# Two-layer language-model tower: token mixing, causal attention and expert routing

A Trainium2 kernel in raw Bass, and a series of changes to it. Each change is traced through the code, then its result is given.

Each iteration `i` of the main loop runs three stages on different sequences: the token layer (`tok`) on sequence `i`, the attention layer (`att`) on `i - 1`, and the output projection and expert routing (`routed`) on `i - 2`. The tensor, vector and scalar engines walk the same 48 slots, and each in a slot calls `core("tok", i, n)`, then `core("att", i, n - ATT_SLOT)`, then the blocks named for that slot. The tensor engine fills a ring of 20 places in `bank[0]` and `bank[1]` with scores and turned maxima, and the vector engine reads them; `bank[2]` to `bank[4]` carry turned scores and contexts, and `bank[5]` to `bank[7]` are shared by the loop's projections and its other transposes. Inside the loop nothing but counted semaphores orders the engines: `count` and `run_count` turn an iteration and a position into the number of increments to await, with each `"tok"` run counted ahead of the `"att"` run of its iteration.

## The inputs

The reference program's inputs, by name, type and shape:

~~~text
x: int32 [16, 256]
L0_tok_emb: float32 [8000, 256]
L0_tok_w_o: float32 [256, 256]
L0_tok_w1: float32 [256, 1024]
L0_tok_b1: float32 [1024]
L0_tok_w2: float32 [1024, 256]
L0_tok_b2: float32 [256]
L0_tok_gamma1: float32 [256]
L0_tok_beta1: float32 [256]
L0_tok_gamma2: float32 [256]
L0_tok_beta2: float32 [256]
L0_attn_WQ: float32 [256, 256]
L0_attn_bQ: float32 [256]
L0_attn_WK: float32 [256, 256]
L0_attn_bK: float32 [256]
L0_attn_WV: float32 [256, 256]
L0_attn_bV: float32 [256]
L0_attn_WO: float32 [16, 256]
L0_attn_bO: float32 [256]
L0_ffn_Wg: float32 [256, 8]
L0_ffn_W1: float32 [8, 256, 1024]
L0_ffn_b1: float32 [8, 1024]
L0_ffn_W2: float32 [8, 1024, 256]
L0_ffn_b2: float32 [8, 256]
~~~

## The kernel

This version passes the check below. Parts that the changes do not touch are left out, as marked.

~~~python
from contextlib import ExitStack
import concourse.bass as bass
from concourse import mybir
P = 128
ALU = mybir.AluOpType
ACT = mybir.ActivationFunctionType
F32 = mybir.dt.float32
F32R = mybir.dt.float32r
BF16 = mybir.dt.bfloat16
I32 = mybir.dt.int32
AX_X = mybir.AxisListType.X
EPS = 1e-5
MASKED = -400000.0
ROW_EXTRA = 4
DMA = 16
NEWTON = 3
SLOTS = 48
ATT_SLOT = 21
RING = [("S", 0), ("S", 1), ("S", 2), ("S", 3), ("S", 4), ("S", 5), ("M", 0), ("S", 6), ("S", 7), ("S", 8), ("S", 9),
        ("M", 1), ("S", 10), ("S", 11), ("S", 12), ("S", 13), ("M", 2), ("S", 14), ("S", 15), ("M", 3)]
RING_SLOT = [*range(19), 20]
TURNED_SLOT = [7, 8, 9, 10, 12, 13, 14, 15, 17, 18, 19, 20, 21, 22, 23, 24]
VALUE_SLOT = [12, 17, 22, 26]
ATT_BANK, ATT_LEFT = [7, 5, 6, 7, 5, 6, 7, 5], [0, 0, 0, 1, 2, 3, 4, 5]
TOK_BANK, TOK_LEFT = [7, 6, 7, 7, 7, 6, 7, 5], [0, 0, 1, 3, 4, 2, 5, 0]
ATT_TURN_SLOT = [16, 17, 18, 19, 20, 21, 22, 23]
TOK_TURN_SLOT = [33, 35, 37, 42, 44, 45, 46, 47]
DOWN_SLOT = [0, 1, 4, 5]
UP = [(39, 6), (41, 5), (43, 6), (45, 5)]
STEADY_VECTOR = 82
STEADY_POOL = 3
def lm_tower_kernel(nc, x, emb, w_o, w1, b1, w2, b2, gamma1, beta1, gamma2, beta2,
                    WQ, bQ, WK, bK, WV, bV, WO, bO, Wg, mW1, mb1, mW2, mb2, out):
    B, S = x.shape
    V, D = emb.shape
    F = w1.shape[1]
    E, _, MF = mW1.shape
    HD = WO.shape[0]
    H = D // HD
    T = S // P
    C2 = D // P
    NF = F // P
    N = B * S
    CAP = -(-N // E)
    CT = CAP // P
    G = H // 4
    NB = H // 2
    ROW = D + ROW_EXTRA
    NT = N // P
    NR = len(RING)
    assert (T, C2, NF, HD, CT, G) == (2, 2, 8, 16, 4, 4) and MF == F and B >= 4
    NOWHERE = 1 << 20
    SCALE = float(HD) ** -0.5
    slots_dram = nc.dram_tensor("expert_slots", [E * CAP, ROW], F32).ap()
    with ExitStack() as ctx:
        def sb(name, shape, dt=F32):
            return ctx.enter_context(nc.sbuf_tensor(name, shape, dt))
        def sem(name):
            return ctx.enter_context(nc.semaphore(name))
        bank = [ctx.enter_context(nc.psum_tensor(f"bank{k}", [P, 512], F32))[:] for k in range(8)]
# ... lines 61 to 81 left out
        ROWS = dict(gamma1=0, beta1=1, b2=2, gamma2=3, beta2=4, bV=5, bO=6, bQ=7, bK=8)
# ... lines 83 to 98 left out
        QS = {s: sb(f"QS_{s}", [P, NB, S], F32R) for s in ("tok", "att")}
        KS = {s: sb(f"KS_{s}", [P, NB, 2, S], F32R) for s in ("tok", "att")}
# ... lines 101 to 104 left out
        CU = sb("CU", [P, G, S])
# ... lines 106 to 119 left out
        NORMS = ("x1", "y", "h1", "h2")
# ... lines 121 to 165 left out
        ring_filled = sem("ring_filled")
        ring_read = sem("ring_read")
        neg_ready = sem("neg_ready")
        scores = sem("scores")
# ... lines 170 to 236 left out
        def after(eng, semaphore, value):
            if not isinstance(value, int) or value > 0:
                eng.wait_ge(semaphore, value)
        def after_apart(eng, semaphore, value):
            if not isinstance(value, int) or value > 0:
                eng.wait_ge(semaphore, value)
                eng.sem_inc(passed, 1)
        def count(i, lag, per, c):
            return i * per + (c - lag * per)
        def run_count(s, i, per, c):
            if isinstance(i, int) and i in (0, B):
                return (2 * i - (i == B)) * per + c
            return i * (2 * per) + ((-1 if s == "tok" else 0) * per + c)
        def first_run(i, per, c):
            return run_count("att" if isinstance(i, int) and i == B else "tok", i, per, c)
        def active(i, steady):
            return (True, True, True) if steady else (i < B, 1 <= i <= B, 2 <= i)
        def iterations(eng, body):
            for i in (0, 1):
                body(i, active(i, False))
            with eng.Fori(2, B, 1) as i:
                body(i, active(i, True))
            for i in (B, B + 1):
                body(i, active(i, False))
        block = ctx.enter_context(nc.Block())
        N_LOADS = 20
# ... lines 263 to 265 left out
            def load(dst, src):
                sp.dma_start(dst, src).then_inc(loaded, DMA)
# ... lines 268 to 282 left out
            def iteration(i, on):
                if on[2]:
                    after(sp, h2_ready, count(i, 2, 1, 1))
                    sp.dma_start(out_rows[:, bass.ds(count(i, 2, T, 0), T), :], h2row[:, :, 0:D]).then_inc(out_stored, DMA)
# ... lines 287 to 303 left out
        def _(pool):
# ... lines 305 to 339 left out
            def link(ins, i):
                ins.then_inc(pool_step, 1)
                steps[1] += 1
                after_apart(pool, pool_step, i * steps[0] + steps[1])
            def gather(i, now):
                link(pool.tensor_copy(gidx[:], idx_all[:, bass.ds(i * T, T)]), now)
                for t in range(T):
                    pool.indirect_dma_start(xg[:, t, :], None, emb, bass.IndirectOffsetOnAxis(gidx[:, t:t + 1], 0)
                                            ).then_inc(gathered, DMA)
            def take_values(i):
                after_apart(pool, gathered, count(i, 0, T * DMA, T * DMA))
                pool.tensor_copy(values["tok"][:, :, :, 0:HD],
                                 xg[:].rearrange("p t (h d) -> p t h d", h=H)).then_inc(values_ready["tok"], 1)
# ... lines 353 to 361 left out
            def iteration(i, on):
                tok, att, routed = on
                at_start = steps[1]
                if tok:
# ... lines 366 to 368 left out
                if att:
                    if routed:
                        after_apart(pool, h2_ready, count(i, 2, 1, 1))
                    after_apart(pool, h1_ready, count(i, 1, 1, 1))
# ... lines 373 to 375 left out
                if tok:
# ... lines 377 to 384 left out
                    ins.then_inc(x1b_ready, 1)
                if routed:
                    link(pool.tensor_scalar(tokid[:], tokid[:], float(S), None, ALU.add), i)
                    after_apart(pool, scattered, count(i, 2, T * DMA, DMA))
# ... lines 389 to 419 left out
        def _(act):
            def core(s, i, n):
                if n in TURNED_SLOT:
                    h = TURNED_SLOT.index(n)
                    g, r = h // 4, h % 4
                    after(act, scores, run_count(s, i, H, h + 1))
                    after(act, ctx_done, run_count(s, i, G, g - 1))
                    a = 0 if s == "tok" else P
                    act.activation(prob[:, g % 2, r, a:], bank[2 + h % 2][:, a:], ACT.Exp,
                                   scale=SCALE).then_inc(probs, 1)
                if n in VALUE_SLOT:
                    g = VALUE_SLOT.index(n)
                    after(act, ctx_done, run_count(s, i, G, g + 1))
                    if g == 0:
                        if s == "tok":
                            after(act, ctx_turned["att"], count(i, 2, T, T))
                        elif i < B if isinstance(i, int) else True:
                            after(act, ctx_turned["tok"], count(i, 0, T, T))
                    act.activation(CU[:, g, :], bank[4][:, 0:S], ACT.Copy).then_inc(ctx_copied, 1)
# ... lines 439 to 448 left out
            def apply(k, dst, src):
                for t in range(T):
                    ins = act.activation(dst[:, t, :], src[:, t, :], ACT.Identity,
                                         bias=shift[k][:, t:t + 1], scale=rstd[k][:, t:t + 1])
                return ins
            def leave(dst, k):
                return act.activation(dst, bank[k].rearrange("p (c q) -> p c q", c=C2), ACT.Copy)
            def relu(i, pair_of, k):
                after(act, up_done, count(i, 0, NF // 2, pair_of + 1))
                for f in (2 * pair_of, 2 * pair_of + 1):
                    ins = act.activation(hid[:, f, 0:S], bank[k][:, (f % 2) * S:(f % 2 + 1) * S],
                                         ACT.Relu, bias=b1_sb[:, f:f + 1])
                ins.then_inc(relu_act, 1)
            def repeat(parts, places, who):
                flat = parts[:].rearrange("p t b l w -> p (t b) l w")
                for src, dst in places:
                    ins = act.activation(flat[:, :, dst, :], flat[:, :, src, :], ACT.Copy)
                ins.then_inc(who, 1)
# ... lines 467 to 472 left out
            def iteration(i, on):
                tok, att, routed = on
                for n in range(SLOTS):
                    if tok:
                        core("tok", i, n)
                    if att:
                        core("att", i, n - ATT_SLOT)
                    if n == 11 and att:
                        after(act, h1_stats, count(i, 1, 1, 1))
# ... lines 482 to 491 left out
                    if n in ATT_TURN_SLOT and att:
                        m = ATT_TURN_SLOT.index(n)
                        stack("att", i - 1, m, ATT_BANK[m])
                    if n == 24 and routed:
                        after(act, z_turned, count(i, 2, 1, 1))
                        act.activation(zT[:], bank[6][0:HD, 0:S], ACT.Copy).then_inc(zT_ready, 1)
                    if n == 31 and tok:
                        after(act, ctxnT_turned, count(i, 0, 1, 1))
                        leave(ctxnT, 7).then_inc(ctxnT_ready, 1)
                    if n == 28 and routed:
                        after(act, h2_stats, count(i, 2, 1, 1))
                        apply("h2", normed_h2, h2row[:, :, 0:D]).then_inc(h2_normed, 1)
                    if n == 32 and tok:
                        after(act, x_split, count(i, 0, 1, 2))
                        repeat(xq_parts, ((1, 4), (2, 3), (1, 0)), x_parts)
                    if n == 32 and routed:
                        after(act, h2_turned, count(i, 2, 1, 1))
                        leave(h2T, 6).then_inc(h2T_ready, 1)
                    if n == 35 and tok:
                        after(act, x1_stats, count(i, 0, 1, 1))
                        after(act, x1b_ready, i)
                        apply("x1", normed, resid).then_inc(x1_normed, 1)
                    if n == 37 and routed:
                        after(act, shifted, count(i, 2, 1, 1))
                        act.activation(lexp[:], lsh[:], ACT.Exp).then_inc(exped, 1)
# ... lines 517 to 525 left out
                    if n in TOK_TURN_SLOT and tok:
                        m = TOK_TURN_SLOT.index(n)
                        stack("tok", i + 1, m, TOK_BANK[m])
            iterations(act, iteration)
# ... lines 530 to 536 left out
        def _(dve):
            done = [0]
            def const(ins):
                ins.then_inc(vec_const, 1)
                done[0] += 1
                dve.wait_ge(vec_const, done[0])
# ... lines 543 to 560 left out
            def link(ins, apart=False):
                ins.then_inc(vector_step, 1)
                links[2] += 1
                (after_apart if apart else after)(dve, vector_step, links[0] * links[1] + links[2])
            def newton(k):
                link(dve.scalar_tensor_tensor(out=corr[:], in0=rstd[k][:], scalar=-0.5, in1=rstd[k][:],
                                              op0=ALU.mult, op1=ALU.mult))
                link(dve.tensor_tensor(corr[:], corr[:], var[:], ALU.mult))
                link(dve.scalar_tensor_tensor(out=rstd[k][:], in0=corr[:], scalar=1.5, in1=rstd[k][:],
                                              op0=ALU.add, op1=ALU.mult))
            def moments(k, src):
                for t in range(T):
                    ins = dve.bn_stats(stats[:, t, :], src[:, t, 0:D])
                link(ins, apart=True)
                for t in range(T):
                    ins = dve.bn_aggr(mv[k][:, t, :], stats[:, t, :])
                link(ins)
                link(dve.tensor_scalar(var[:], mv[k][:, :, 1], EPS, None, ALU.add))
                link(dve.tensor_scalar(halved[:], var[:].bitcast(I32), 1, None, ALU.logical_shift_right))
                link(dve.tensor_scalar(rstd[k][:].bitcast(I32), halved[:], -1.0, float(0x5F3759DF), ALU.mult, ALU.add))
            def deviation(k):
                for _ in range(NEWTON):
                    newton(k)
                return dve.scalar_tensor_tensor(out=shift[k][:], in0=mv[k][:, :, 0], scalar=-1.0, in1=rstd[k][:],
                                                op0=ALU.mult, op1=ALU.mult)
            def core(s, i, n):
                if n not in RING_SLOT:
                    return
                n = RING_SLOT.index(n)
                kind, index = RING[n]
                filled = run_count(s, i, NR, n + 1)
                after(dve, ring_filled, filled)
                if kind == "M":
                    dve.tensor_copy(negmaxT[0:4, index, :], bank[n % 2][0:4, 0:S]).then_inc(ring_read, 1)
                    return
                h = index
                if s == "tok":
                    src, dst = bank[n % 2].rearrange("p (t k) -> p t k", t=T), blockmax[:, 0:T, h]
                else:
                    src, dst = bank[n % 2][:, 0:3 * P].rearrange("p (b k) -> p b k", b=3), blockmax[:, :, h]
                dve.tensor_reduce(dst, src, AX_X, ALU.max).then_inc(ring_read, 1)
                if h % 4 == 3:
                    after(dve, ring_read, filled)
                    heads = slice(h - 3, h + 1)
                    if s == "att":
                        link(dve.tensor_tensor(blockmax[:, 1, heads], blockmax[:, 1, heads],
                                               blockmax[:, 2, heads], ALU.max))
                    dve.tensor_scalar(negmax[:, :, heads], blockmax[:, 0:T, heads], -1.0, None,
                                      ALU.mult).then_inc(neg_ready, 1)
            def normalise_ctx(s, i, lag, banks):
                for t in range(T):
                    after(dve, ctx_turned[s], count(i, lag, T, t + 1))
                    tile = bank[banks[t]].rearrange("p (h w) -> p h w", w=32)
                    link(dve.reciprocal(recip[:, t, :], tile[:, :, HD]))
                    dve.tensor_tensor(ctxn[:, t], tile[:, :, 0:HD],
                                      recip[:, t, :].rearrange("p (h a) -> p h a", a=1).to_broadcast([P, H, HD]),
                                      ALU.mult).then_inc(ctx_normed[s], 1)
            def split(dst, src, who):
                a = 1 if dst is xq_parts else 0
                flat, src = dst[:].rearrange("p t b l w -> p (t b) l w"), src[:].rearrange("p t (b w) -> p (t b) w", b=NB)
                link(dve.tensor_copy(flat[:, :, a, :], src))
                dve.tensor_tensor(flat[:, :, a + 1, :], src, flat[:, :, a, :].bitcast(F32),
                                  ALU.subtract).then_inc(who, 1)
            def biased(k, bias):
                return (bank[k].rearrange("p (t d) -> p t d", t=T),
                        rows[:, ROWS[bias]:ROWS[bias] + 1, :].to_broadcast([P, T, D]))
            def relu(i, pair_of, k):
                after(dve, up_done, count(i, 0, NF // 2, pair_of + 1))
                for f in (2 * pair_of, 2 * pair_of + 1):
                    ins = dve.tensor_scalar(hid[:, f, 0:S], bank[k][:, (f % 2) * S:(f % 2 + 1) * S],
                                            b1_sb[:, f:f + 1], 0.0, ALU.add, ALU.max)
                ins.then_inc(relu_dve, 1)
            def spread(stat):
                return stat[:].rearrange("p (t a) -> p t a", a=1).to_broadcast([P, T, E])
            def iteration(i, on):
                tok, att, routed = on
                links[0] = i
                at_start = links[2]
                for n in range(SLOTS):
                    if tok:
                        core("tok", i, n)
                    if att:
                        core("att", i, n - ATT_SLOT)
                    if n == 2 and routed:
                        normalise_ctx("att", i, 2, (5, 6))
                        after(dve, ctx_normed["att"], count(i, 2, T, T))
# ... lines 647 to 660 left out
                    if n == 8 and att:
                        if routed:
                            after(dve, h1b_ready, count(i, 2, 1, 1))
                            after(dve, h1_normed, count(i, 2, 1, 1))
                        for t in range(T):
                            ins = dve.scalar_tensor_tensor(out=scaled_y[:, t, :], in0=resid[:, t, :],
                                                           scalar=mv["y"][:, t, 0:1], in1=rows[:, ROWS["gamma2"], :],
                                                           op0=ALU.subtract, op1=ALU.mult)
                        link(ins)
                        for t in range(T):
                            ins = dve.scalar_tensor_tensor(out=h1[:, t, :], in0=scaled_y[:, t, :],
                                                           scalar=rstd["y"][:, t:t + 1], in1=rows[:, ROWS["beta2"], :],
                                                           op0=ALU.mult, op1=ALU.add)
                        ins.then_inc(h1_ready, 1)
                    if n == 9 and att:
                        after(dve, h1_ready, count(i, 1, 1, 1))
                        moments("h1", h1)
                    if n == 10 and att:
                        deviation("h1").then_inc(h1_stats, 1)
                    if n == 13 and att:
                        after(dve, q_proj, count(i, 1, 1, 1))
                        after(dve, turned["tok"], count(i, 0, 2 * G, 2 * G))
                        dve.tensor_tensor(unsplit[:], *biased(7, "bQ"), ALU.add).then_inc(q_ready, 1)
                        after(dve, q_ready, count(i, 1, 1, 1))
                        split(xq_parts, unsplit, q_split)
                    if n == 14 and att:
                        after(dve, k_proj, count(i, 1, 1, 1))
                        after(dve, q_split, count(i, 1, 1, 1))
                        after(dve, turned["att"], count(i, 1, 2 * G, 0))
                        dve.tensor_tensor(unsplit[:], *biased(5, "bK"), ALU.add).then_inc(k_ready, 1)
                        after(dve, k_ready, count(i, 1, 1, 1))
                        split(k_parts, unsplit, k_split)
                    if n == 15 and att:
                        after(dve, v_proj, count(i, 1, 1, 1))
                        after(dve, ctx_done, first_run(i, G, 0))
                        for t in range(T):
                            ins = dve.tensor_tensor(values["att"][:, t, :, 0:HD],
                                                    bank[6][:, t * D:(t + 1) * D].rearrange("p (h d) -> p h d", h=H),
                                                    rows[:, ROWS["bV"], :].rearrange("p (h d) -> p h d", h=H), ALU.add)
                        ins.then_inc(values_ready["att"], 1)
                    if n == 26 and routed:
                        after(dve, z_out, count(i, 2, 1, 1))
                        after(dve, h1b_ready, count(i, 2, 1, 1))
                        after(dve, out_stored, count(i, 2, DMA, DMA))
                        after(dve, scattered, count(i, 2, T * DMA, DMA))
                        dve.tensor_tensor(h2row[:, :, 0:D], bank[7].rearrange("p (t d) -> p t d", t=T), h1b[:],
                                          ALU.add).then_inc(h2_ready, 1)
                        after(dve, h2_ready, count(i, 2, 1, 1))
                        moments("h2", h2row)
                    if n == 27 and routed:
                        deviation("h2").then_inc(h2_stats, 1)
                        dve.tensor_copy(h2row[:, :, D + 2], mv["h2"][:, :, 0])
                        dve.tensor_copy(h2row[:, :, D + 3], rstd["h2"][:])
                    if n == 29 and tok:
                        normalise_ctx("tok", i, 0, (5, 6))
                    if n == 31 and tok:
                        after(dve, gathered, count(i, 0, T * DMA, 2 * T * DMA))
                        if att:
                            after(dve, turned["att"], count(i, 1, 2 * G, 2 * G))
                        split(xq_parts, xg, x_split)
                    if n == 33 and tok:
                        after(dve, attn_out, count(i, 0, 1, 1))
                        for t in range(T):
                            ins = dve.tensor_tensor(resid[:, t, :].rearrange("p (h d) -> p h d", h=H),
                                                    bank[5][:, t * D:(t + 1) * D].rearrange("p (h d) -> p h d", h=H),
                                                    values["tok"][:, t, :, 0:HD], ALU.add)
                        ins.then_inc(x_added, 1)
                        after(dve, x_added, count(i, 0, 1, 1))
                        moments("x1", resid)
                    if n == 34 and tok:
                        deviation("x1").then_inc(x1_stats, 1)
                    if n == 36 and routed:
                        after(dve, logits, count(i, 2, 1, 1))
                        dve.tensor_copy(lg[:], bank[5][:, 0:T * E].rearrange("p (t e) -> p t e", t=T)
                                        ).then_inc(logits_read, 1)
                        after(dve, logits_read, count(i, 2, 1, 1))
                        link(dve.tensor_reduce(lmax[:], lg[:], AX_X, ALU.max))
                        dve.tensor_tensor(lsh[:], lg[:], spread(lmax), ALU.subtract).then_inc(shifted, 1)
                        link(dve.tensor_tensor(eq[:], lg[:], spread(lmax), ALU.is_equal))
                        link(dve.tensor_tensor(eqr[:], eq[:], rev[:], ALU.mult))
                        link(dve.tensor_reduce(first[:], eqr[:], AX_X, ALU.max))
                        link(dve.tensor_tensor(onehot[:], eqr[:], spread(first), ALU.is_equal))
                        dve.tensor_copy(onehotb[:], onehot[:]).then_inc(onehot_ready, 1)
                    if n == 38 and routed:
                        after(dve, exped, count(i, 2, 1, 1))
                        link(dve.tensor_reduce(lsum[:], lexp[:], AX_X, ALU.add))
                        dve.reciprocal(h2row[:, :, D], lsum[:])
                    if n == 41 and routed:
                        after(dve, ranked, count(i, 2, 1, 1))
                        link(dve.tensor_tensor(posr[:], bank[7][:, 0:T * E].rearrange("p (t e) -> p t e", t=T),
                                               counts[:].rearrange("p (a e) -> p a e", a=1).to_broadcast([P, T, E]),
                                               ALU.add))
                        dve.tensor_tensor(counts[:], counts[:], bank[7][:, T * E:T * E + E],
                                          ALU.add).then_inc(ranks_read, 1)
                        link(dve.tensor_tensor(sel[:], onehot[:], posr[:], ALU.mult))
                        link(dve.tensor_reduce(locf[:], sel[:], AX_X, ALU.add))
                        dve.tensor_scalar(over[:], locf[:], float(CAP), float(NOWHERE), ALU.is_ge, ALU.mult)
                        link(dve.tensor_tensor(sel[:], onehot[:], ebase[:], ALU.mult))
                        link(dve.tensor_reduce(slotf[:], sel[:], AX_X, ALU.add))
                        link(dve.tensor_tensor(slotf[:], slotf[:], locf[:], ALU.add))
                        link(dve.tensor_tensor(slotf[:], slotf[:], over[:], ALU.add))
                        dve.tensor_copy(sloti[:], slotf[:]).then_inc(slot_ready, 1)
                    for pair_of in (1, 3):
                        if n == UP[pair_of][0] + 1 and tok:
                            relu(i, pair_of, UP[pair_of][1])
                return links[2] - at_start
            links[0] = 0
# ... lines 768 to 801 left out
        def _(pe):
            def turn(k, tile, who):
                for c in range(C2):
                    for t in range(T):
                        ins = pe.transpose(bank[k][:, c * S + t * P:c * S + (t + 1) * P],
                                           tile[:, t, c * P:(c + 1) * P], ident[:])
                ins.then_inc(who, 1)
            def project(k, srcT, w, who):
                for t in range(T):
                    for c in range(C2):
                        ins = pe.matmul(bank[k][:, t * D:(t + 1) * D], srcT[:, c, t * P:(t + 1) * P], w[:, c, :],
                                        start=(c == 0), stop=(c == C2 - 1))
                ins.then_inc(who, 1)
            def turn_ctx(s, banks, who):
                for t in range(T):
                    for g in range(G):
                        ins = pe.transpose(bank[banks[t]][:, g * P:(g + 1) * P], CU[:, g, t * P:(t + 1) * P], ident[:])
                    ins.then_inc(who, 1)
            def turn_parts(s, i, m, k, left):
                if left:
                    after(pe, stacked[s], count(i, 0, 2 * G, left))
                parts = xq_parts if s == "tok" or m % 2 else k_parts
                for b in range(2):
                    block_of = 2 * (m // 2) + b
                    for t in range(T):
                        first_place = 1 if parts is xq_parts and m % 2 == 0 else 0
                        src = parts[:, t, block_of, first_place:first_place + 4, :].rearrange("p l w -> p (l w)")
                        ins = pe.transpose(bank[k][:, b * S + t * P:b * S + (t + 1) * P].bitcast(F32R), src, identr[:])
                ins.then_inc(turned[s], 1)
            def core(s, i, n):
                causal = s == "att"
                seq = i - 1 if causal else i
                if n in RING_SLOT:
                    place = RING_SLOT.index(n)
                    kind, index = RING[place]
                    tile = bank[place % 2]
                    after(pe, ring_read, run_count(s, i, NR, place - 1))
                    if kind == "S":
                        h = index
                        after(pe, stacked[s], count(seq, 0, 2 * G, 2 * (h // 4) + 2))
                        for t in range(T):
                            col, keys = (t * P, (t + 1) * P) if causal else (t * S, S)
                            ins = pe.matmul(tile[:, col:col + keys], QS[s][:, h // 2, t * P:(t + 1) * P],
                                            KS[s][:, h // 2, h % 2, 0:keys], start=True, stop=not causal)
                            if causal:
                                d = col + t * P
                                ins = pe.matmul(tile[:, d:d + P], identb[:], maskq[:], start=False, stop=True)
                    else:
                        after(pe, neg_ready, run_count(s, i, G, index + 1))
                        for t in range(T):
                            ins = pe.transpose(tile[0:4, t * P:(t + 1) * P], negmax[:, t, 4 * index:4 * index + 4],
                                               ident[:])
                    ins.then_inc(ring_filled, 1)
                if n in TURNED_SLOT:
                    h = TURNED_SLOT.index(n)
                    g, r = h // 4, h % 4
                    tile = bank[2 + h % 2]
                    after(pe, ring_read, run_count(s, i, NR, RING.index(("M", g)) + 1))
                    after(pe, probs, run_count(s, i, H, h - 1))
                    pe.matmul(tile.rearrange("p (k q) -> p k q", k=T), identr[:, r:r + 1].to_broadcast([P, P]),
                              negmaxT[:, g:g + 1, :].to_broadcast([P, T, S]), start=True, stop=False,
                              skip_group_check=True)
                    for kt in range(T):
                        q0 = kt * P if causal else 0
                        col = (T - 1 - kt) * S + q0 if causal else kt * S
                        ins = pe.matmul(tile[:, col:col + S - q0], KS[s][:, h // 2, h % 2, kt * P:(kt + 1) * P],
                                        QS[s][:, h // 2, q0:S], start=False, stop=not causal, skip_group_check=True)
                        if causal:
                            ins = pe.matmul(tile[:, col:col + P], identb[:], maskk[:], start=False, stop=True,
                                            skip_group_check=True)
                    ins.then_inc(scores, 1)
                if n in VALUE_SLOT:
                    g = VALUE_SLOT.index(n)
                    after(pe, values_ready[s], count(seq, 0, 1, 1))
                    after(pe, probs, run_count(s, i, H, 4 * g + 4))
                    after(pe, ctx_copied, run_count(s, i, G, g))
                    for kt in range(T):
                        q0 = kt * P if causal else 0
                        col = (T - 1 - kt) * S + q0 if causal else kt * S
                        for r in range(4):
                            ins = pe.matmul(bank[4][32 * r:32 * r + 32, q0:S], values[s][:, kt, 4 * g + r, :],
                                            prob[:, g % 2, r, col:col + S - q0],
                                            start=(kt == 0), stop=(kt == T - 1), skip_group_check=True)
                    ins.then_inc(ctx_done, 1)
# ... lines 886 to 892 left out
            def iteration(i, on):
                tok, att, routed = on
                for n in range(SLOTS):
                    if tok:
                        core("tok", i, n)
                    if att:
                        core("att", i, n - ATT_SLOT)
                    if n == 0 and att:
                        after(pe, stacked["tok"], 2 * G * (B + 1) if not tok else count(i, 0, 2 * G, 2 * G))
                    if n in DOWN_SLOT and att:
                        t, half = divmod(DOWN_SLOT.index(n), 2)
                        if t and routed:
                            after(pe, ctx_normed["att"], count(i, 2, T, 1))
                        for f in range(half * NF // 2, (half + 1) * NF // 2):
                            if t == 0:
                                after(pe, relu_dve if f // 2 % 2 else relu_act, count(i, 1, 2, f // 4 + 1))
                            ins = pe.matmul(bank[(7, 5)[t]][:, 0:D], hid[:, f, t * P:(t + 1) * P], w2_sb[:, f, :],
                                            start=(f == 0), stop=(f == NF - 1))
                        if half:
                            ins.then_inc(down_done, 1)
                    if n == 1 and routed:
                        after(pe, ctx_copied, run_count("att", i - 1, G, G))
                        turn_ctx("att", (5, 6), ctx_turned["att"])
                    if n == 12 and att:
                        if routed:
                            after(pe, ctx_normed["att"], count(i, 2, T, T))
                        after(pe, h1_normed, count(i, 1, 1, 1))
                        turn(6, normed_h1, h1_turned)
                    if n == 13 and att:
                        after(pe, h1T_ready, count(i, 1, 1, 1))
                        project(7, h1T, wq_sb, q_proj)
                    if n == 14 and att:
                        project(5, h1T, wk_sb, k_proj)
                    if n == 15 and att:
                        project(6, h1T, wv_sb, v_proj)
                    if n in ATT_TURN_SLOT and att:
                        m = ATT_TURN_SLOT.index(n)
                        if m == 0:
                            after(pe, k_parted, count(i, 1, 1, 1))
                        if m == 1:
                            after(pe, q_parted, count(i, 1, 1, 1))
                        if m == 2:
                            after(pe, values_ready["att"], count(i, 1, 1, 1))
                        turn_parts("att", i - 1, m, ATT_BANK[m], ATT_LEFT[m])
                    if n == 24 and routed:
                        if att:
                            after(pe, stacked["att"], count(i, 1, 2 * G, 6))
                        after(pe, z_ready, count(i, 2, 1, 1))
                        for t in range(T):
                            ins = pe.transpose(bank[6][0:HD, t * P:(t + 1) * P], zsum[:, t, :], ident[:])
                        ins.then_inc(z_turned, 1)
                    if n == 25 and routed:
                        if att:
                            after(pe, stacked["att"], count(i, 1, 2 * G, 7))
                        else:
                            after(pe, ranks_read, count(i, 3, 1, 1))
                        after(pe, zT_ready, count(i, 2, 1, 1))
                        for t in range(T):
                            ins = pe.matmul(bank[7][:, t * D:(t + 1) * D], zT[:, t * P:(t + 1) * P], wo_sb[:],
                                            start=True, stop=True)
                        ins.then_inc(z_out, 1)
                    if n == 28 and tok:
                        after(pe, ctx_copied, run_count("tok", i, G, G))
                        if att:
                            after(pe, stacked["att"], count(i, 1, 2 * G, 2 * G))
                        else:
                            after(pe, stacked["tok"], count(i, 0, 2 * G, 2 * G))
                        turn_ctx("tok", (5, 6), ctx_turned["tok"])
                    if n == 31 and tok:
                        after(pe, ctx_normed["tok"], count(i, 0, T, T))
                        if routed:
                            after(pe, h2_ready, count(i, 2, 1, 1))
                        turn(7, ctxn[:].rearrange("p t h d -> p t (h d)"), ctxnT_turned)
                    if n == 32 and tok:
                        after(pe, ctxnT_ready, count(i, 0, 1, 1))
                        project(5, ctxnT, w_o_sb, attn_out)
                    if n == 31 and routed:
                        after(pe, h2_normed, count(i, 2, 1, 1))
                        turn(6, normed_h2, h2_turned)
                    if n == 35 and routed:
                        after(pe, h2T_ready, count(i, 2, 1, 1))
                        if tok:
                            after(pe, x_added, count(i, 0, 1, 1))
                        for t in range(T):
                            for c in range(C2):
                                ins = pe.matmul(bank[5][:, t * E:(t + 1) * E], h2T[:, c, t * P:(t + 1) * P],
                                                wg_sb[:, c, :], start=(c == 0), stop=(c == C2 - 1))
                        ins.then_inc(logits, 1)
                    if n in TOK_TURN_SLOT and tok:
                        m = TOK_TURN_SLOT.index(n)
                        if m == 0:
                            after(pe, x_parts, count(i, 0, 1, 2))
                        if m == 3 and routed:
                            after(pe, ranks_read, count(i, 2, 1, 1))
                        if m == 5:
                            after(pe, relu_act, count(i, 0, 2, 2))
                        if m == 7:
                            after(pe, relu_dve, count(i, 0, 2, 2))
                        turn_parts("tok", i + 1, m, TOK_BANK[m], TOK_LEFT[m])
                    if n == 37 and tok:
                        if routed:
                            after(pe, logits_read, count(i, 2, 1, 1))
                        after(pe, x1_normed, count(i, 0, 1, 1))
                        turn(5, normed, x1_turned)
                    for pair_of, (slot, k) in enumerate(UP):
                        if n == slot and tok:
                            if pair_of == 0:
                                after(pe, x1T_ready, count(i, 0, 1, 1))
                                after(pe, stacked["tok"], count(i, 0, 2 * G, 2 * G + 2))
                            if pair_of == 2:
                                after(pe, relu_act, count(i, 0, 2, 1))
                            if pair_of == 3:
                                after(pe, relu_dve, count(i, 0, 2, 1))
                            for f in (2 * pair_of, 2 * pair_of + 1):
                                for c in range(C2):
                                    ins = pe.matmul(bank[k][:, (f % 2) * S:(f % 2 + 1) * S],
                                                    w1_sb[:, c, f * P:(f + 1) * P], x1T[:, c, :],
                                                    start=(c == 0), stop=(c == C2 - 1))
                            ins.then_inc(up_done, 1)
                    if n == 40 and routed:
                        after(pe, onehot_ready, count(i, 2, 1, 1))
                        if tok:
                            after(pe, stacked["tok"], count(i, 0, 2 * G, 2 * G + 3))
                        pe.matmul(bank[7][:, 0:E], before[:], onehotb[:, 0, :], start=True, stop=True)
                        pe.matmul(bank[7][:, E:2 * E], before[:], onehotb[:, 1, :], start=True, stop=False)
                        pe.matmul(bank[7][:, E:2 * E], onesb[:], onehotb[:, 0, :], start=False, stop=True)
                        pe.matmul(bank[7][:, 2 * E:3 * E], onesb[:], onehotb[:, 0, :], start=True, stop=False)
                        pe.matmul(bank[7][:, 2 * E:3 * E], onesb[:], onehotb[:, 1, :], start=False, stop=True
                                  ).then_inc(ranked, 1)
            iterations(pe, iteration)
            with pe.Fori(0, E // 2, 1) as j:
                for k in range(2):
                    e = j * 2 + k
                    pe.wait_ge(e_normed, e + 1)
                    for c in range(C2):
                        for t in range(CT):
                            ins = pe.transpose(bank[c][:, t * P:(t + 1) * P], xen[:, t, c * P:(c + 1) * P], ident[:])
                    ins.then_inc(e_turned, 1)
                    pe.wait_ge(eT_ready, e + 1)
# ... lines 1032 to 1048 left out
_INS = ["x", "L0_tok_emb", "L0_tok_w_o", "L0_tok_w1", "L0_tok_b1", "L0_tok_w2", "L0_tok_b2", "L0_tok_gamma1",
# ... lines 1050 to 1052 left out
_OUTS = [((16, 256, 256), "float32")]
def kernel(**inputs):
# ... lines 1055 to 1060 left out
    for name in _INS:
        a = _np.ascontiguousarray(inputs[name])
        arrays[f"in_{name}_dram"] = a
        args.append(nc.dram_tensor(f"in_{name}_dram", a.shape, _mybir.dt.from_np(a.dtype), kind="ExternalInput").ap())
    for i, (shape, dtype) in enumerate(_OUTS):
        dt = _mybir.dt.from_np(_np.dtype(dtype))
        args.append(nc.dram_tensor(f"out_{i}_dram", shape, dt, kind="ExternalOutput").ap())
# ... lines 1068 to 1071 left out
~~~

## The check

Each version is built for the chip and then run in the instruction-level simulator with its race detector on. The run must end, and the outputs must be finite and agree with the reference within bounds. A version can fail by a data race (a PSUM bank conflict among them), a semaphore race, a deadlock, NaN or inf, wrong values, a read of memory that it has not written, or a refusal by the build. The simulator fills memory that was never written with NaN and refuses most reads of bytes that still belong to an earlier tile.

## Change 1, to the kernel above

~~~diff
--- before.py
+++ after.py
@@ -727,9 +727,9 @@
                         ins.then_inc(x_added, 1)
                         after(dve, x_added, count(i, 0, 1, 1))
                         moments("x1", resid)
-                    if n == 34 and tok:
+                    if n == 33 and tok:
                         deviation("x1").then_inc(x1_stats, 1)
-                    if n == 36 and routed:
+                    if n == 35 and routed:
                         after(dve, logits, count(i, 2, 1, 1))
                         dve.tensor_copy(lg[:], bank[5][:, 0:T * E].rearrange("p (t e) -> p t e", t=T)
                                         ).then_inc(logits_read, 1)
@@ -741,11 +741,11 @@
                         link(dve.tensor_reduce(first[:], eqr[:], AX_X, ALU.max))
                         link(dve.tensor_tensor(onehot[:], eqr[:], spread(first), ALU.is_equal))
                         dve.tensor_copy(onehotb[:], onehot[:]).then_inc(onehot_ready, 1)
-                    if n == 38 and routed:
+                    if n == 37 and routed:
                         after(dve, exped, count(i, 2, 1, 1))
                         link(dve.tensor_reduce(lsum[:], lexp[:], AX_X, ALU.add))
                         dve.reciprocal(h2row[:, :, D], lsum[:])
-                    if n == 41 and routed:
+                    if n == 40 and routed:
                         after(dve, ranked, count(i, 2, 1, 1))
                         link(dve.tensor_tensor(posr[:], bank[7][:, 0:T * E].rearrange("p (t e) -> p t e", t=T),
                                                counts[:].rearrange("p (a e) -> p a e", a=1).to_broadcast([P, T, E]),
~~~

The change moves four blocks of the vector engine's program one slot earlier: `deviation("x1")` and the blocks that wait for `logits`, `exped` and `ranked`. Two things are to be checked: whether `logits`, `exped` and `ranked` can each reach the awaited count without vector work placed after that wait, and whether `deviation("x1")` reads `var`, `mv["x1"]` and `rstd["x1"]` only after `moments` has completed them.

The tensor engine issues the logits in slot 35, behind `h2T_ready` and `x_added`; the vector engine gives `x_added` in slot 33. Attention place 14, in that same tensor slot, needs 13 ring reads, and place 12 is read in vector slot 33. `exped` follows `shifted`, which the logits block emits in vector slot 35 and the scalar engine awaits in slot 37. The rank matmuls in slot 40 need `onehot_ready`, also from vector slot 35. Head 10 there needs 17 ring reads, and place 16 is read in vector slot 37, ahead of the `exped` wait. Vector slot 40 has no ring place, because 19 is absent from `RING_SLOT`. No wait thus rests on vector work placed after it.

`deviation("x1")` now stands directly below `moments("x1", resid)`. Inside `moments`, `link` puts an increment of `vector_step` and a wait for it on the last `bn_aggr`, on `var` and on `rstd[k]`. All three are complete before `deviation` reads them, and the number of links per iteration stays the same.

Verdict: it passes the check.

Result: the version passed the check.

## Change 2, to the kernel above

~~~diff
--- before.py
+++ after.py
@@ -963,13 +963,13 @@
                         if routed:
                             after(pe, h2_ready, count(i, 2, 1, 1))
                         turn(7, ctxn[:].rearrange("p t h d -> p t (h d)"), ctxnT_turned)
-                    if n == 32 and tok:
+                    if n == 31 and tok:
                         after(pe, ctxnT_ready, count(i, 0, 1, 1))
                         project(5, ctxnT, w_o_sb, attn_out)
-                    if n == 31 and routed:
+                    if n == 32 and routed:
                         after(pe, h2_normed, count(i, 2, 1, 1))
                         turn(6, normed_h2, h2_turned)
-                    if n == 35 and routed:
+                    if n == 34 and routed:
                         after(pe, h2T_ready, count(i, 2, 1, 1))
                         if tok:
                             after(pe, x_added, count(i, 0, 1, 1))
@@ -989,7 +989,7 @@
                         if m == 7:
                             after(pe, relu_dve, count(i, 0, 2, 2))
                         turn_parts("tok", i + 1, m, TOK_BANK[m], TOK_LEFT[m])
-                    if n == 37 and tok:
+                    if n == 36 and tok:
                         if routed:
                             after(pe, logits_read, count(i, 2, 1, 1))
                         after(pe, x1_normed, count(i, 0, 1, 1))
@@ -1009,7 +1009,7 @@
                                                     w1_sb[:, c, f * P:(f + 1) * P], x1T[:, c, :],
                                                     start=(c == 0), stop=(c == C2 - 1))
                             ins.then_inc(up_done, 1)
-                    if n == 40 and routed:
+                    if n == 39 and routed:
                         after(pe, onehot_ready, count(i, 2, 1, 1))
                         if tok:
                             after(pe, stacked["tok"], count(i, 0, 2 * G, 2 * G + 3))
~~~

The change moves five blocks of the tensor engine's program by one slot: the `attn_out` projection, the logits, the `x1` turn and the rank matmuls go earlier, the `h2` turn later. Two things are to be checked: whether each new write to `bank[5]`, `bank[6]` and `bank[7]` follows the last read of their previous contents, and whether `logits_read` and `onehot_ready` can arrive where they are now awaited.

In slot 31 `after(pe, ctx_normed["tok"], count(i, 0, T, T))` covers the vector reads of `bank[5]` and `bank[6]`, so the projection in slot 31 and the `h2` turn in slot 32 find them free; without `tok`, the `zT_ready` wait of slot 25 covers `bank[6]`. `ctxnT_ready` answers the turn just above it. The logits in slot 34 follow `x_added`, emitted when `attn_out` has been read. For `i = B`, `h2T_ready` covers `bank[5]`: its scalar instruction of slot 32 follows the last `stack` call of slot 23, in a queue that the Trainium skill's PSUM page calls strict FIFO. The `x1` turn waits for `logits_read`. With `tok`, the ranks overwrite block 2 in `bank[7]` and wait for `2 * G + 3` stacked blocks, which includes it; without `tok`, they overwrite `z_out`, read before `h2_ready` and so before `h2_normed`.

The vector engine awaits the logits in slot 36, after attention place 15. The tensor engine fills that place in slot 36 ahead of the `x1` turn, so `logits_read` arrives. The same vector block ends with `onehot_ready`. Before the ranks in slot 39, place 18 needs 17 reads, ended in vector slot 37; `ranked` is awaited in slot 41 only.

Verdict: it passes the check.

Result: the version passed the check.

## Change 3, to the kernel above

~~~diff
--- before.py
+++ after.py
@@ -15,7 +15,7 @@
 DMA = 16
 NEWTON = 3
 SLOTS = 48
-ATT_SLOT = 21
+ATT_SLOT = 18
 RING = [("S", 0), ("S", 1), ("S", 2), ("S", 3), ("S", 4), ("S", 5), ("M", 0), ("S", 6), ("S", 7), ("S", 8), ("S", 9),
         ("M", 1), ("S", 10), ("S", 11), ("S", 12), ("S", 13), ("M", 2), ("S", 14), ("S", 15), ("M", 3)]
 RING_SLOT = [*range(19), 20]
~~~

The change lowers `ATT_SLOT` from 21 to 18, so the tensor, vector and scalar engines start the attention layer's `core` three slots earlier in each iteration. Two things are to be checked: whether the `stacked["att"]` counts needed by the scores can arrive at their new slots, and whether the `ring_filled` and `ring_read` counts from `run_count` match the order in which the `"tok"` and `"att"` places are issued.

Heads 0 to 3 need `2 * (h // 4) + 2` = 2 counts of `stacked["att"]`, now from slot 18 on. The tensor engine turns blocks 0 and 1 in slots 16 and 17, and the scalar engine calls `stack` for them in the same slots. Head 4 falls in slot 22 and needs 4 counts, from blocks of slots 16 to 19. These counts can arrive.

For `i = 1`, `run_count` gives `"tok"` the ring counts 21 to 40 and `"att"` 41 to 60. Yet `RING_SLOT` keeps `"tok"` place 19 in slot 20, while attention places 0 and 1 now stand in slots 18 and 19. After `"tok"` place 18 both counters are 39. The tensor engine's attention place 0 needs 39 reads, passes, and brings `ring_filled` to 40. The vector engine, in slot 18, wants 41 for that place and does not read it. In slot 19 the tensor engine wants `ring_read` at 40 before filling attention place 1, and it stays at 39. The 41st fill and the 40th read wait for each other.

Verdict: it deadlocks.

Result: the version deadlocked.

~~~text
DeadlockException: Deadlock detected!
simulate(): machine quiescent with 18 timeline(s) still parked — deadlock:
  core 0 I-1552: parked on SemWait { wait: SyncWait { sync_type: semaphore, id: 109, ant_name: Some("ring_filled"), wait_mode: sem_ge_imm, wait_value: Some(41), wait_reg: None }, receive_overhead_ns: 7 }
  core 0 I-1554: parked on DeviceAcquire { device: Engine { engine: DVE, component: WAIT_STAGE }, role: OTHER, parts: DeviceParts { mask: 65535, mode: 0 } }
  core 0 I-1556: parked on DeviceAcquire { device: Engine { engine: DVE, component: WAIT_STAGE }, role: OTHER, parts: DeviceParts { mask: 65535, mode: 0 } }
  core 0 I-1558: parked on DeviceAcquire { device: Engine { engine: DVE, component: WAIT_STAGE }, role: OTHER, parts: DeviceParts { mask: 65535, mode: 0 } }
[cut]
~~~

## Change 4, to the kernel above

~~~diff
--- before.py
+++ after.py
@@ -683,14 +683,14 @@
                         dve.tensor_tensor(unsplit[:], *biased(7, "bQ"), ALU.add).then_inc(q_ready, 1)
                         after(dve, q_ready, count(i, 1, 1, 1))
                         split(xq_parts, unsplit, q_split)
-                    if n == 14 and att:
+                    if n == 15 and att:
                         after(dve, k_proj, count(i, 1, 1, 1))
                         after(dve, q_split, count(i, 1, 1, 1))
                         after(dve, turned["att"], count(i, 1, 2 * G, 0))
                         dve.tensor_tensor(unsplit[:], *biased(5, "bK"), ALU.add).then_inc(k_ready, 1)
                         after(dve, k_ready, count(i, 1, 1, 1))
                         split(k_parts, unsplit, k_split)
-                    if n == 15 and att:
+                    if n == 16 and att:
                         after(dve, v_proj, count(i, 1, 1, 1))
                         after(dve, ctx_done, first_run(i, G, 0))
                         for t in range(T):
@@ -698,7 +698,7 @@
                                                     bank[6][:, t * D:(t + 1) * D].rearrange("p (h d) -> p h d", h=H),
                                                     rows[:, ROWS["bV"], :].rearrange("p (h d) -> p h d", h=H), ALU.add)
                         ins.then_inc(values_ready["att"], 1)
-                    if n == 26 and routed:
+                    if n == 28 and routed:
                         after(dve, z_out, count(i, 2, 1, 1))
                         after(dve, h1b_ready, count(i, 2, 1, 1))
                         after(dve, out_stored, count(i, 2, DMA, DMA))
~~~

On the vector engine, the change moves the `k_proj` and `v_proj` blocks one slot later and the block that forms `h2row` and calls `moments("h2")` from slot 26 to 28. Two things are to be checked: whether `k_split` and `values_ready["att"]` can arrive for the work that waits on them, and whether `deviation("h2")` uses the `var`, `mv["h2"]` and `rstd["h2"]` of the same sequence.

The `k_proj` block in vector slot 15 needs `k_proj` from tensor slot 14 and `q_split` from vector slot 13. The tensor engine awaits `k_parted` in slot 16, after its ring fills of slots 15 and 16. The `v_proj` block in vector slot 16 needs `v_proj` from tensor slot 15. `values_ready["att"]` is awaited in tensor slot 18, whose ring fill asks for 17 reads, ended by place 16 in vector slot 16 ahead of that block. Both signals arrive.

`deviation("h2")` remains in slot 27, while `moments("h2", h2row)` now stands in slot 28. The last line of `moments` writes `rstd[k]`, and `newton` begins by reading `rstd[k][:]` as `in0` and `in1`. `routed` is first true at `i = 2`, so there slot 27 reads `rstd["h2"]` before that first `moments` has filled it. The bytes were never written, and the read is refused. At that point `var` also still holds the variance of `moments("h1", h1)` from slot 9, so a chip would store wrong statistics.

Verdict: it reads memory that it has not written, or goes out of bounds.

Result: the version read memory that it had not written, or went out of bounds.

~~~text
RuntimeError: Attempt to read data for sbuf tensor rstd_h2 (id: 73) accessed memory that's uninitialized
~~~
